# A change to a kernel

A Trainium2 kernel in raw Bass. Each change is traced through the code before it is run; then its result is given, and at the end why.

## The inputs

From the reference program:

~~~python
kernel_name = 'mk_gnn_preln_d2_gnn_r8_703ef8'
~~~

The reference program's inputs, by name, type and shape:

~~~text
x: float32 [6250, 256]
src: int32 [106250]
dst: int32 [106250]
edge_weight: float32 [106250]
L0_gnn_ln6_g: float32 [256]
L0_gnn_ln6_b: float32 [256]
L0_gnn_W6: float32 [256, 256]
L0_gnn_b6: float32 [256]
L0_gnn_ln7_g: float32 [256]
L0_gnn_ln7_b: float32 [256]
L0_gnn_W7: float32 [256, 256]
L0_gnn_b7: float32 [256]
L0_gnn_Wp: float32 [256, 256]
L0_gnn_bp: float32 [256]
L1_gnn_gat_W: float32 [256, 256]
L1_gnn_att_src: float32 [4, 64]
L1_gnn_att_dst: float32 [4, 64]
L1_gnn_gat_bias: float32 [256]
L1_gnn_prelu1_a: float32 [256]
L1_gnn_Wq: float32 [256, 256]
L1_gnn_bq: float32 [256]
L1_gnn_Wk: float32 [256, 256]
L1_gnn_bk: float32 [256]
L1_gnn_Wv: float32 [256, 256]
L1_gnn_bv: float32 [256]
L1_gnn_Wskip: float32 [256, 256]
L1_gnn_bskip: float32 [256]
L1_gnn_prelu2_a: float32 [256]
~~~

## The kernel

This version passes the check below. Parts that the changes do not touch are left out, as marked.

~~~python
from contextlib import ExitStack
import concourse.bass as bass
from concourse import mybir
F32 = mybir.dt.float32
I32 = mybir.dt.int32
I16 = mybir.dt.int16
ALU = mybir.AluOpType
ACT = mybir.ActivationFunctionType
P = 128
N = 6250
E = 106250
D = 256
H = 4
# ... lines 14 to 22 left out
RW = D + 1
AGW = 264
UW = 16
GW = UW * P
NGW = NC // UW
NBW = 4
QW = 4
RB = 32
NLOOP = 8
LN_EPS = 1e-5
BIG = 1.0e30
# ... lines 34 to 41 left out
class Tally:
    def __init__(self, eng, sem):
        self.eng, self.sem, self.base, self.k = eng, sem, 0, 0
    def at(self, base):
        self.base, self.k = base, 0
    def chain(self, ins):
        self.k += 1
        ins.then_inc(self.sem, 1)
        self.eng.wait_ge(self.sem, self.base + self.k)
        return ins
def load_pack(nc, m, eng, g):
    both = eng.value_load(m.ctw[0:1, bass.ds(g * TW + TW - 1, 1)]) & TABLE_BITS
# ... lines 54 to 65 left out
def hold(m, eng):
    eng.sem_inc(m.held[str(eng.engine)], 1)
# ... lines 68 to 74 left out
def prepare(nc, m, a):
# ... lines 76 to 83 left out
    with ExitStack() as c:
# ... lines 85 to 130 left out
        def _(pool):
# ... lines 132 to 136 left out
            nc.gpsimd.memset(m.ident[:], 0.0).then_inc(s_set, 1)
# ... lines 138 to 201 left out
        def _(dve):
# ... lines 203 to 343 left out
            y.chain(nc.vector.tensor_scalar(m.mk01[:, :, 1, 1:UW], lastE[:, :, 0:UW - 1][:, :, ::-1], -BIG, None, ALU.mult))
            for j, e in ((0, 0), (1, UW - 1)):
                y.chain(nc.vector.tensor_tensor(m.mkFL[:, :, j, :], rel, rel[:, :, e:e + 1].broadcast_to([P, NGW, UW]), ALU.not_equal))
            y.chain(nc.vector.tensor_scalar(m.mkFL[:], m.mkFL[:], -BIG, None, ALU.mult))
# ... lines 348 to 355 left out
            nc.vector.tensor_scalar(mks[:], mks[:], -1.0, BIG, ALU.add, ALU.mult).then_inc(s_seg, 1)
# ... lines 357 to 370 left out
        def _(pe):
# ... lines 372 to 385 left out
            for c_ in range(NCH):
                n_ = min(P, NC - c_ * P)
                to = psX[0:n_, c_ * P:c_ * P + P] if c_ < 4 else psD[0:n_, (c_ - 3) * P:(c_ - 2) * P]
                last = nc.tensor.transpose(to, m.relW[:, c_ * P:c_ * P + n_], m.ident[:])
# ... lines 390 to 395 left out
            with pe.If(total > 0):
                with pe.Fori(0, NGW) as g:
                    nwin, xb = load_wide(nc, m, pe, g, ("nwin", "xb"))
                    hold(m, pe)
                    with pe.If(nwin > 1):
                        with pe.Fori(1, nwin) as i:
# ... lines 402 to 416 left out
            nc.tensor.transpose(psD[:, 0:NT], disT[:], m.ident[0:NT, 0:NT]).then_inc(s_dT, 1)
# ... lines 418 to 427 left out
        def _(act):
# ... lines 429 to 434 left out
            def normalise(j, part_, kind, s_nm, s_nrm):
                act.wait_ge(s_nm, j + 1)
                for i in range(LB):
                    to = h[:, j * LB + i, :]
                    last = nc.scalar.activation(to, to, kind, scale=r[:, part_, i:i + 1], bias=nm[:, part_, i:i + 1])
# ... lines 440 to 470 left out
            for j in ON_ACT:
                for i in range(j * LB, j * LB + LB):
                    last = nc.scalar.activation(h[:, i, :], h[:, i, :], ACT.Copy, scale=dis[:, i:i + 1])
                last.then_inc(s_sca, 1)
            act.wait_ge(s_col, 16)
def gcn_layer(nc, m, tag, layer):
# ... lines 477 to 482 left out
    with ExitStack() as c:
        sb = lambda n, s, d=F32: c.enter_context(nc.sbuf_tensor(tag + n, s, d))
        sem = semaphores(nc, c, tag)
        psb = lambda n: c.enter_context(nc.psum_tensor(tag + n, [P, 512], F32))
        G = sb("G", [P, NBW, UW, D])
# ... lines 488 to 490 left out
        own, rec, xin = sb("own", [P, D]), sb("rec", [P, RW]), sb("xin", [P, D])
        res, dis = rec[:, 0:D], rec[:, D:RW]
        a, o1r, o2, nb, xb = sb("a", [P, D]), sb("o1", [P, RW]), sb("o2", [P, D]), sb("nb", [P, D]), sb("xb", [P, D])
# ... lines 494 to 496 left out
        ps, psT, psO, psP, psG = (psb(n) for n in ("ps", "psT", "psO", "psP", "psG"))
# ... lines 498 to 504 left out
        def _(pool):
            nc.gpsimd.memset(stage[:], 0.0).then_inc(s_zero, 1)
            for g in range(NGW):
# ... lines 508 to 510 left out
                for u in range(UW):
                    pool.indirect_dma_start(G[:, b, u, :], None, table, IOA(ap=m.srcI[:, g * UW + u:g * UW + u + 1],
                                                                            axis=0)).then_inc(s_g[b][u // QW], 16)
        @block.sync
        def _(sp):
# ... lines 516 to 539 left out
            with sp.Fori(0, NGW) as k:
# ... lines 541 to 544 left out
                with sp.If(nwin > 1):
                    with sp.Fori(1, nwin) as i:
# ... lines 547 to 552 left out
        def _(dve):
# ... lines 554 to 560 left out
            def node(n, between):
# ... lines 562 to 571 left out
                y.chain(nc.vector.scalar_tensor_tensor(o1, psO[:, 0:D], dis, bias, ALU.mult, ALU.add))
                if layer == 1:
                    y.chain(nc.vector.scalar_tensor_tensor(o1, o1, 0.0, res, ALU.max, ALU.add))
                    nc.vector.tensor_copy(o1r[:, D:RW], dis)
# ... lines 576 to 600 left out
            with dve.Fori(0, NGW) as k:
                nwin, past = load_pack(nc, m, dve, k)
                base = past + k
                with dve.Fori(0, nwin) as i:
# ... lines 605 to 621 left out
        def _(pe):
            def turn(n, src, ready, done):
                pe.wait_ge(ready, n + 1)
                hold(m, pe)
                nc.tensor.transpose(psT[:, 0:P], src[:, 0:P], m.ident[:])
                nc.tensor.transpose(psT[:, P:2 * P], src[:, P:2 * P], m.ident[:]).then_inc(done, 1)
# ... lines 628 to 632 left out
            def step(n, j):
                if j == 0:
                    turn(n, a, s_add, s_turn)
                if j == 1:
                    multiply(n, 0, psO, weight, D, s_lt, s_prod)
# ... lines 638 to 649 left out
            with pe.Fori(0, NGW // NBW) as t:
                for b in range(NBW):
                    nwin, past = load_pack(nc, m, pe, t * NBW + b)
                    base = past + (t * NBW + b)
                    with pe.Fori(0, nwin) as i:
                        w = base + i
                        for u in range(UW):
# ... lines 657 to 661 left out
                            if u == UW - 1:
                                pe.wait_ge(s_scol, w + 1)
                                nc.tensor.matmul(ps[0:1, 0:D], scol[:], stage[:], start=False, stop=False)
# ... lines 665 to 667 left out
                            last = nc.tensor.matmul(ps[:, 0:D], oh[:, u, :], G[:, b, u, :], start=(u == 0), stop=(u == UW - 1))
# ... lines 669 to 677 left out
        def _(act):
# ... lines 679 to 691 left out
            def result(n):
# ... lines 693 to 696 left out
                nc.scalar.activation(t3[:], psG[:, 0:AGW], ACT.Copy, scale=rd[:, 0:1]).then_inc(s_res, 1)
            act.wait_ge(s_zero, 1)
            act.sem_inc(s_ev, 1)
            with act.Fori(0, NGW) as k:
                nwin, past = load_pack(nc, m, act, k)
                base = past + k
                with act.Fori(0, nwin) as i:
# ... lines 704 to 707 left out
                    nc.scalar.activation(stage[:], ps[:, 0:D], ACT.Copy).then_inc(s_ev, 1)
# ... lines 709 to 715 left out
def gat_layer(nc, m):
# ... lines 717 to 720 left out
    with ExitStack() as c:
        sb = lambda n, s, d=F32: c.enter_context(nc.sbuf_tensor(tag + n, s, d))
        sem = semaphores(nc, c, tag)
        psb = lambda n, s: c.enter_context(nc.psum_tensor(tag + n, s, F32))
        G, Gp = sb("G", [P, NBW, UW, AGW]), sb("Gp", [P, 2, UW, AGW])
        oh, ohT = sb("oh", [P, 2, UW, P]), sb("ohT", [P, UW, P])
        relx, relz, scol, stage = sb("relx", [P, UW]), sb("relz", [P, UW]), sb("scol", [P, H]), sb("stage", [P, AGW])
        win, winx, mkr = sb("win", [P, 2, H]), sb("winx", [P, H]), sb("mkr", [H, 2, 3 * (P + 1)])
        relb = sb("relb", [P, 2, UW * P], I16)
        L, F, W, M, W2 = (sb(n, [P, H, UW]) for n in ("L", "F", "W", "M", "W2"))
        T, z, mkx = sb("T", [P, 2, H, UW]), sb("z", [P, H, UW + 1]), sb("mkx", [P, 2, H, UW])
        run, In, Lb, Out = sb("run", [H, P + 1]), sb("In", [H, P]), sb("Lb", [H, P + 1]), sb("Out", [H, P])
        pf, rec, e = sb("pf", [1, H]), sb("rec", [P, AGW]), sb("e", [P, 2, H])
        v, v2, t4, lt, q_ = sb("v", [P, D]), sb("v2", [P, D]), sb("t4r", [P, RW]), sb("lt", [P, 2, P]), sb("q", [P, RW])
        mx, ls, m2, ab, sm, rs = (sb(n, [P, H]) for n in ("mx", "ls", "m2", "ab", "sm", "rs"))
        psA, psP, ps, psN, psO, psR = (psb("psA", [P, 512]), psb("psP", [P, 512]), psb("ps", [P, 512]), psb("psN", [P, 512]),
                                       psb("psO", [P, 512]), psb("psR", [P, 512]))
        psW = psb("psW", [P, 512])
        psB = psR[:, 256:256 + 2 * H].rearrange("p (j h) -> p j h", j=2)
        psF = psR[:, 272:272 + H]
# ... lines 741 to 743 left out
        s_win = [sem(f"win{b}") for b in range(2)]
        s_rb = [sem(f"rb{b}") for b in range(2)]
        (s_zero, s_relx, s_oh, s_hT, s_pa, s_aq, s_pw, s_agx, s_ev, s_scol, s_pf, s_mkx, s_L, s_F, s_s1, s_rt, s_run, s_Lb, s_In,
         s_s2, s_cpy, s_bt, s_edge, s_W2, s_M, s_z, s_exp, s_lastM, s_gp, s_xch, s_xoh, s_xpa, s_xpu, s_xwin, s_own,
         s_node, s_ex, s_exn, s_e, s_used, s_red, s_x1, s_turn, s_lt, s_prod, s_res, s_st) = (sem(n) for n in (
             "zero", "relx", "oh", "hT", "pa", "aq", "pw", "agx", "ev", "scol", "pf", "mkx", "L", "F", "s1", "rt", "run", "Lb", "In",
             "s2", "cpy", "bt", "edge", "W2", "M", "z", "exp", "lastM", "gp", "xch", "xoh", "xpa", "xpu", "xwin", "own",
             "node", "ex", "exn", "e", "used", "red", "x1", "turn", "lt", "prod", "res", "st"))
        block = c.enter_context(nc.Block())
        heads = lambda t_: t_.rearrange("p u (h c) -> p u h c", h=H)
        uh = lambda t_: t_.rearrange("p h u -> p u h")
        flat = lambda t_: t_.rearrange("p h u -> p (h u)")
        cols = lambda t_, k: t_[:, bass.ds(k * UW, UW)]
        KN = 9
        def passes(eng, body):
            body(0, 0, 0, 0, None)
            with nc.Fori(0, (NGW - 1) // NLOOP, engines=bass.OrderedEngineSet([eng.engine]), hint_back_edge=True) as t:
                past = None
                for j in range(1, NLOOP + 1):
                    past = body(t * NLOOP + j, t * (NLOOP // NBW) + j // NBW, t * (NLOOP // 2) + j // 2, j % NBW, past)
            past = None
            for k in range((NGW - 1) // NLOOP * NLOOP + 1, NGW + 1):
                past = body(k, k // NBW, k // 2, k % NBW, past)
        def parts(k):
            if not isinstance(k, int):
# ... lines 769 to 771 left out
        def _(pool):
            nc.gpsimd.memset(run[:], -BIG)
            nc.gpsimd.memset(Lb[:], -BIG)
            nc.gpsimd.memset(t4[:], 1.0)
            nc.gpsimd.memset(stage[:], 0.0).then_inc(s_zero, 1)
            for g in range(NGW):
# ... lines 778 to 780 left out
                for u in range(UW):
                    pool.indirect_dma_start(G[:, b, u, :], None, m.t3, IOA(ap=m.srcI[:, g * UW + u:g * UW + u + 1],
                                                                           axis=0)).then_inc(s_g[b], 16)
        @block.sync
        def _(sp):
# ... lines 786 to 800 left out
            def window(k, r):
                d0, = load_wide(nc, m, sp, k, ("d0",))
                sp.dma_start(win[:, r, :], m.t3[bass.ds(d0, P), ROW:AGW]).then_inc(s_win[r], 16)
            def row_masks(k, r):
                sp.dma_start(mkr[:, r, :], m.rmask[bass.ds(k * (3 * (P + 1)), 3 * (P + 1))].partition_broadcast(H)).then_inc(s_mk[r], 16)
            def body(k, kq, kh, b, past):
# ... lines 807 to 812 left out
                if not isinstance(k, int) or k + 2 < NGW:
                    sp.wait_ge(s_pa, k + 1)
                    hold(m, sp)
                    window(k + 2, b % 2)
                if logits:
                    d0, = load_wide(nc, m, sp, k, ("d0",))
                    nwin, xb = load_pack(nc, m, sp, k)
                    with sp.If(nwin > 1):
                        with sp.Fori(1, nwin) as i:
# ... lines 822 to 824 left out
                if not isinstance(k, int) or k + 2 < NGW:
# ... lines 826 to 828 left out
                if agg:
# ... lines 830 to 833 left out
                    with sp.If(nwin > 1):
                        with sp.Fori(1, nwin) as i:
# ... lines 836 to 849 left out
        def _(dve):
            y = Tally(dve, s_node)
            def one_hot(k, b, q):
                if not (isinstance(k, int) and k < 2):
# ... lines 854 to 858 left out
            def turned_hot(b, value, q):
                dve.wait_ge(s_rb[b % 2], value)
                hold(m, dve)
                nc.vector.tensor_scalar(ohT[:, q * QW:q * QW + QW, :].rearrange("p u e -> p (u e)"),
                                        relb[:, b % 2, q * QW * P:(q + 1) * QW * P], m.iotap[:, 0:1], None,
                                        ALU.is_equal).then_inc(s_hT, 1)
            def extra_turned(b, i, fill):
                nc.vector.tensor_scalar(ohT[:].rearrange("p u e -> p (u e)"), relb[:, b % 2, :], m.steps[:, bass.ds(i, 1)],
# ... lines 867 to 869 left out
            def extra_hot(k, i, fill, ch):
                nc.vector.tensor_scalar(relz[:], cols(m.relW, k), m.steps[:, bass.ds(i, 1)], None, ALU.subtract).then_inc(s_xch, 1)
                dve.wait_ge(s_xch, ch + 1)
                for u in range(UW):
                    last = nc.vector.tensor_scalar(ohT[:, u, :], m.iota[:], relz[:, u:u + 1], None, ALU.is_equal)
# ... lines 875 to 878 left out
            def node_maxima(n):
# ... lines 880 to 886 left out
                y.chain(nc.vector.tensor_scalar(mx[:], sums[:, :, HC], 0.0, -BIG, ALU.is_equal, ALU.mult))
# ... lines 888 to 927 left out
            def logits_more(k, b, nwin, xb, xb1):
                hold(m, dve)
                with dve.If(nwin > 1):
                    with dve.Fori(1, nwin) as i:
# ... lines 932 to 936 left out
                        nc.vector.tensor_tensor(uh(L[:]), uh(L[:]), psA[:, 0:H * UW].rearrange("p (u h) -> p u h", h=H),
                                                ALU.add).then_inc(s_xpu, 1)
                        dve.wait_ge(s_xpu, xb + i)
                        hold(m, dve)
            def aggregate_more(k, nwin, xb, filled, scored):
                hold(m, dve)
                with dve.If(nwin > 1):
                    with dve.Fori(1, nwin) as i:
                        dve.wait_ge(s_agx, xb + i)
                        dve.wait_ge(s_pa, scored)
# ... lines 947 to 950 left out
            def weigh(b, q):
                us = slice(q * QW, q * QW + QW)
                part = lambda t_: heads(t_[:, :, 0:ROW])[:, us, :, 0:HC]
                nc.vector.tensor_tensor(part(Gp[:, b % 2]), part(G[:, b]), uh(p)[:, us].unsqueeze(3).broadcast_to([P, QW, H, HC]),
                                        ALU.mult).then_inc(s_gp, 1)
            def body(k, kq, kh, b, past):
# ... lines 957 to 963 left out
                if logits:
                    dve.wait_ge(s_g[b], kq * GL + GL)
                    dve.wait_ge(s_pa, k + 1)
                    hold(m, dve)
                    nc.vector.tensor_tensor(uh(L[:]), heads(G[:, b, :, 0:ROW])[:, :, :, HC],
                                            psA[:, 0:H * UW].rearrange("p (u h) -> p u h", h=H), ALU.add).then_inc(s_L, 1)
                if agg:
# ... lines 971 to 973 left out
                    nc.vector.tensor_scalar(scol[:], psF, m.rcolW[:, bass.ds(k - 1, 1)], None, ALU.mult).then_inc(s_scol, 1)
                if logits:
                    dve.wait_ge(s_L, k * 2 + 1)
                    logits_more(k, b, nwin, xb, xb1)
                    nc.vector.scalar_tensor_tensor(L[:], L[:], 0.2, L[:], ALU.mult, ALU.max).then_inc(s_L, 1)
# ... lines 979 to 982 left out
                if logits:
# ... lines 984 to 986 left out
                    nc.vector.tensor_tensor_scan(flat(F[:]), flat(mkx[:, 0]), flat(L[:]), -BIG, ALU.add, ALU.max).then_inc(s_F, 1)
                    dve.wait_ge(s_F, k + 1)
                    hold(m, dve)
                    nc.vector.tensor_tensor_scan(flat(W[:])[:, ::-1], flat(mkx[:, 1]), flat(F[:])[:, ::-1], -BIG,
# ... lines 991 to 999 left out
                if logits:
                    dve.wait_ge(s_mk[r], kh * 16 + 16)
                    dve.wait_ge(s_rt, k + 1)
                    hold(m, dve)
                    nc.vector.tensor_tensor_scan(run[:, 1:P + 1], mkr[:, r, 0:128], psR[0:H, P:2 * P], run[:, 0:1],
                                                 ALU.add, ALU.max).then_inc(s_run, 1)
                    nc.vector.tensor_tensor_scan(Lb[:, 0:P][:, ::-1], mkr[:, r, 129:257][:, ::-1], psR[0:H, 0:P][:, ::-1], -BIG,
# ... lines 1007 to 1009 left out
                    nc.vector.tensor_tensor(In[:], run[:, 0:P], mkr[:, r, 258:386], ALU.add).then_inc(s_In, 1)
                    dve.wait_ge(s_Lb, k + 1)
                    hold(m, dve)
                    nc.vector.tensor_tensor(Out[:], Lb[:, 1:P + 1], mkr[:, r, 259:387], ALU.add).then_inc(s_s2, 1)
                    dve.wait_ge(s_In, k + 1)
                    hold(m, dve)
                    nc.vector.tensor_copy(run[:, 0:1], run[:, P:P + 1]).then_inc(s_cpy, 1)
# ... lines 1017 to 1022 left out
                if logits:
# ... lines 1024 to 1026 left out
                    nc.vector.tensor_tensor(T[:], edge.unsqueeze(2).broadcast_to([P, 2, H, UW]),
                                            psB.unsqueeze(3).broadcast_to([P, 2, H, UW]), ALU.add).then_inc(s_edge, 1)
# ... lines 1029 to 1032 left out
                    nc.vector.tensor_tensor(W2[:], T[:, 0], W[:], ALU.max).then_inc(s_W2, 1)
# ... lines 1034 to 1039 left out
                    nc.vector.tensor_tensor(z[:, :, 0:UW], L[:], M[:], ALU.subtract)
                    nc.vector.tensor_tensor(z[:, :, UW], psB[:, 0], M[:, :, 0], ALU.subtract).then_inc(s_z, 1)
# ... lines 1042 to 1045 left out
                if logits:
                    if not (isinstance(k, int) and k < 2):
# ... lines 1048 to 1070 left out
        def _(pe):
            def score(k, kh, b, q):
# ... lines 1073 to 1076 left out
                for u in range(q * QW, q * QW + QW):
                    last = nc.tensor.matmul(psA[:, u * H:u * H + H], ohT[:, u, :], win[:, b % 2, :], start=True, stop=True)
                if q == NQ - 1:
                    last.then_inc(s_pa, 1)
            def node_turn(n):
                pe.wait_ge(s_x1, n * 2 + 2)
                hold(m, pe)
                for j in range(2):
                    last = nc.tensor.transpose(psN[:, j * P:j * P + P], t4[:, j * P:j * P + P], m.ident[:])
                last.then_inc(s_turn, 1)
            def node_multiply(n):
                pe.wait_ge(s_lt, n + 1)
                hold(m, pe)
                for j in range(2):
                    nc.tensor.matmul(psO[:, 0:RW], lt[:, j, :], m.wqk[:, j, :], start=(j == 0), stop=False)
                nc.tensor.matmul(psO[:, 0:RW], m.ones[0:1, :], m.bqk[:], start=False, stop=True).then_inc(s_prod, 1)
            def body(k, kq, kh, b, past):
# ... lines 1094 to 1099 left out
                def add(q):
# ... lines 1101 to 1105 left out
                    for u in range(q * QW, q * QW + QW):
                        if u == UW - 1:
                            pe.wait_ge(s_scol, k)
                            for h in range(H):
                                nc.tensor.matmul(ps[0:1, h * SW:h * SW + SW], scol[:, h:h + 1], stage[:, h * SW:h * SW + SW],
                                                 start=False, stop=False)
                        last = nc.tensor.matmul(ps[:, 0:AGW], oh[:, b1, u, :], Gp[:, b1, u, :], start=(u == 0), stop=(u == UW - 1))
                    last.then_inc(s_aq, 1)
                if agg:
                    pe.wait_ge(s_exp, k)
                    hold(m, pe)
                    nc.tensor.matmul(psF, m.ones[0:1, :], pf[:], start=True, stop=True).then_inc(s_pf, 1)
                nwin, xb = load_pack(nc, m, pe, k)
                if logits:
                    with pe.If(nwin > 1):
                        with pe.Fori(1, nwin) as i:
# ... lines 1122 to 1126 left out
                            for u in range(UW):
                                last = nc.tensor.matmul(psA[:, u * H:u * H + H], ohT[:, u, :], winx[:], start=True, stop=True)
# ... lines 1129 to 1131 left out
                if logits:
                    pe.wait_ge(s_s1, k + 1)
                    hold(m, pe)
                    nc.tensor.transpose(psR[0:H, 0:P], W[:, :, 0], m.ident[:])
                    nc.tensor.transpose(psR[0:H, P:2 * P], W[:, :, UW - 1], m.ident[:]).then_inc(s_rt, 1)
# ... lines 1137 to 1139 left out
                if logits:
                    pe.wait_ge(s_s2, k + 1)
                    hold(m, pe)
                    nc.tensor.transpose(psB[:, 0], In[:], m.ident[0:H, 0:H])
                    nc.tensor.transpose(psB[:, 1], Out[:], m.ident[0:H, 0:H]).then_inc(s_bt, 1)
# ... lines 1145 to 1147 left out
                if logits:
                    for j in range(3):
                        nc.tensor.matmul(psW[:], m.ident[:], m.rows[:, 0:2, :], start=True, stop=True)
# ... lines 1151 to 1153 left out
                if agg:
                    with pe.If(nwin1 > 1):
                        with pe.Fori(1, nwin1) as i:
# ... lines 1157 to 1159 left out
                            for u in range(UW):
                                last = nc.tensor.matmul(ps[:, 0:AGW], ohT[:, u, :], Gp[:, b1, u, :], start=(u == 0), stop=(u == UW - 1))
# ... lines 1162 to 1172 left out
        def _(act):
# ... lines 1174 to 1177 left out
            def node_own(n):
                act.wait_ge(s_e, n + 1)
                hold(m, act)
                for h in range(H):
                    last = nc.scalar.activation(v2[:, h * HC:h * HC + HC], rec[:, h * SW:h * SW + HC], ACT.Copy, scale=e[:, 1, h:h + 1])
                last.then_inc(s_used, 1)
            def node_evict(n):
                act.wait_ge(s_turn, n + 1)
                hold(m, act)
                nc.scalar.activation(lt[:].rearrange("p j e -> p (j e)"), psN[:, 0:D], ACT.Copy).then_inc(s_lt, 1)
            def node_result(n):
# ... lines 1189 to 1191 left out
                nc.scalar.activation(q_[:], psO[:, 0:RW], ACT.Copy).then_inc(s_res, 1)
            def finish(n):
                act.wait_ge(s_red, n + 1)
                hold(m, act)
                nc.scalar.activation(stage[:], ps[:, 0:AGW], ACT.Copy).then_inc(s_ev, 1)
# ... lines 1197 to 1199 left out
            def body(k, kq, kh, b, past):
# ... lines 1201 to 1214 left out
                if logits:
# ... lines 1216 to 1221 left out
                    if not (isinstance(k, int) and k < 2):
# ... lines 1223 to 1230 left out
                if agg:
                    node_evict(n1)
                    node_result(n1)
                    with act.If(nwin1 > 1):
                        with act.Fori(1, nwin1) as i:
# ... lines 1236 to 1247 left out
            base, = load_wide(nc, m, act, NGW, ("base",))
            node_exp(base)
            node_own(base)
            node_evict(base)
            node_result(base)
def transformer_layer(nc, m):
    tag = "g4_"
    LD, ST, NQ = 32, 16, UW // QW
    GL = QW * 16
    with ExitStack() as c:
        sb = lambda n, s, d=F32: c.enter_context(nc.sbuf_tensor(tag + n, s, d))
        sem = semaphores(nc, c, tag)
        psb = lambda n, s: c.enter_context(nc.psum_tensor(tag + n, s, F32))
        G = sb("G", [P, NBW, UW, RW])
        oh, ohT, ohx = sb("oh", [P, 4, UW, P]), sb("ohT", [P, UW, P]), sb("ohx", [P, UW, P])
        relx, relz, scol, stage = sb("relx", [P, 2, UW]), sb("relz", [P, UW]), sb("scol", [P, 2]), sb("stage", [P, RW])
        win, winx, junk = sb("win", [P, 2, RW]), sb("winx", [P, RW]), sb("junk", [P, 2, RW])
        mkr = sb("mkr", [1, 2, 3 * (P + 1)])
        relb = sb("relb", [P, 4, UW * P], I16)
        L, p = sb("L", [P, 2, UW]), sb("p", [P, 2, UW + 1])
        F, W, W2, M, Lp = (sb(n, [P, UW]) for n in ("F", "W", "W2", "M", "Lp"))
        T, z = sb("T", [P, 2, UW]), sb("z", [P, UW + 1])
        run, In, Lb, Out = sb("run", [1, P + 1]), sb("In", [1, P]), sb("Lb", [1, P + 1]), sb("Out", [1, P])
        own, xa, an, lt, sa = sb("own", [P, D]), sb("xa", [P, D]), sb("an", [P, RW]), sb("lt", [P, 4, P]), sb("sa", [RB + 1, P])
        v, o, rs = sb("v", [P, D]), sb("o", [P, D]), sb("rs", [P, 1])
        psA, ps, psN, psO, psR = (psb("psA", [P, 2, 512]), psb("ps", [P, 2, 512]), psb("psN", [P, 512]),
                                   psb("psO", [P, 512]), psb("psR", [P, 512]))
        psB, psF = psR[:, 256:258], psR[:, 272:273]
        s_g = [[sem(f"gath{b}{q}") for q in range(NQ)] for b in range(NBW)]
        s_mk = [sem(f"mk{b}") for b in range(2)]
        s_win = [sem(f"win{b}") for b in range(2)]
        s_rb = [sem(f"rb{b}") for b in range(4)]
        (s_zero, s_relx, s_oh, s_hT, s_pa, s_pu, s_aq, s_ok, s_agx, s_ev, s_scol, s_pf, s_F, s_s1, s_rt, s_run, s_Lb, s_In,
         s_s2, s_cpy, s_bt, s_edge, s_W2, s_M, s_z, s_exp, s_gp, s_xch, s_xoh, s_xop, s_xpa, s_xpu, s_xwin, s_own,
         s_sum, s_x1, s_turn, s_lt, s_prod, s_out, s_res, s_st) = (sem(n) for n in (
             "zero", "relx", "oh", "hT", "pa", "pu", "aq", "ok", "agx", "ev", "scol", "pf", "F", "s1", "rt", "run", "Lb", "In",
             "s2", "cpy", "bt", "edge", "W2", "M", "z", "exp", "gp", "xch", "xoh", "xop", "xpa", "xpu", "xwin", "own",
             "sum", "x1", "turn", "lt", "prod", "out", "res", "st"))
        block = c.enter_context(nc.Block())
        cols = lambda t_, k: t_[:, bass.ds(k * UW, UW)]
        def passes(eng, body):
            past = None, None
            for k in range(3):
                past = past[1], body(k, k // NBW, k // 2, k % NBW, past[0])
            with nc.Fori(0, (NGW - 4) // NLOOP, engines=bass.OrderedEngineSet([eng.engine]), hint_back_edge=True) as t:
                past = None, None
                for j in range(3, 3 + NLOOP):
                    past = past[1], body(t * NLOOP + j, t * (NLOOP // NBW) + j // NBW, t * (NLOOP // 2) + j // 2, j % NBW, past[0])
            past = None, None
            for k in range((NGW - 4) // NLOOP * NLOOP + 3, NGW + 2):
                past = past[1], body(k, k // NBW, k // 2, k % NBW, past[0])
        def parts(k):
            if not isinstance(k, int):
                return True, True, True, True
            return k < NGW, 1 <= k <= NGW, k >= 2, k + 1 < NGW
        group = lambda k: min(k, NGW) if isinstance(k, int) else k
        @block.gpsimd
        def _(pool):
            nc.gpsimd.memset(run[:], -BIG)
            nc.gpsimd.memset(Lb[:], -BIG)
# ... lines 1308 to 1312 left out
            for g in range(NGW):
# ... lines 1314 to 1316 left out
                for u in range(UW):
                    if g >= NBW and u % QW == 0:
                        pool.wait_ge(s_aq, (g - NBW) * NQ + u // QW + 1)
                    pool.indirect_dma_start(G[:, b, u, :], None, m.t4, IOA(ap=m.srcI[:, g * UW + u:g * UW + u + 1],
                                                                           axis=0)).then_inc(s_g[b][u // QW], 16)
        @block.sync
        def _(sp):
# ... lines 1324 to 1336 left out
            def window(k, r):
                d0, = load_wide(nc, m, sp, k, ("d0",))
                sp.dma_start(win[:, r, :], m.qk[bass.ds(d0, P), :]).then_inc(s_win[r], 16)
            def places(k, b):
                sp.dma_start(relb[:, b % 4, :], m.relrow[bass.ds(k * (UW * P), UW * P)].partition_broadcast(P)).then_inc(s_rb[b % 4], 16)
            def body(k, kq, kh, b, past):
                logits, chain, agg, lead = parts(k)
                if lead:
                    if not (isinstance(k, int) and k < 3):
# ... lines 1346 to 1348 left out
                    if agg or chain:
                        sp.wait_ge(s_pa, k * UW)
                        hold(m, sp)
                    window(k + 1, (b + 1) % 2)
                if logits:
# ... lines 1354 to 1356 left out
                    sp.dma_start(mkr[:, b % 2, :], m.rmask[bass.ds(k * (3 * (P + 1)), 3 * (P + 1))]
# ... lines 1358 to 1360 left out
                    with sp.If(nwin > 1):
                        with sp.Fori(1, nwin) as i:
# ... lines 1363 to 1365 left out
                if agg:
# ... lines 1367 to 1370 left out
                    with sp.If(nwin > 1):
                        with sp.Fori(1, nwin) as i:
# ... lines 1373 to 1384 left out
        def _(dve):
            def hot(b, u):
                return nc.vector.tensor_scalar(oh[:, b % 4, u, :], m.iota[:], relx[:, b % 2, u:u + 1], None, ALU.is_equal)
            def turned_hot(b, value, q):
                dve.wait_ge(s_rb[b % 4], value)
                hold(m, dve)
                nc.vector.tensor_scalar(ohT[:, q * QW:q * QW + QW, :].rearrange("p u e -> p (u e)"),
# ... lines 1392 to 1398 left out
            def extra_hot(k, i, fill, ch):
                nc.vector.tensor_scalar(relz[:], cols(m.relW, k), m.steps[:, bass.ds(i, 1)], None, ALU.subtract).then_inc(s_xch, 1)
                dve.wait_ge(s_xch, ch + 1)
                for u in range(UW):
                    last = nc.vector.tensor_scalar(ohx[:, u, :], m.iota[:], relz[:, u:u + 1], None, ALU.is_equal)
                last.then_inc(s_xoh, 1)
                dve.wait_ge(s_xoh, fill + 1)
                hold(m, dve)
            def dot(b, u, into, counter):
                nc.vector.tensor_tensor_reduce(out=junk[:, u % 2, :], in0=G[:, b, u, :], in1=psA[:, u % 2, 0:RW], scale=1.0, scalar=0.0,
                                               op0=ALU.mult, op1=ALU.add, accum_out=into[:, u:u + 1]).then_inc(counter, 1)
            def node_sum(n):
                dve.wait_ge(s_ev, n + 1)
                hold(m, dve)
                nc.vector.tensor_scalar(rs[:], stage[:, D:RW], 1e-16, None, ALU.add).then_inc(s_sum, 1)
            def node_inverse(n):
                dve.wait_ge(s_sum, n * 2 + 1)
                hold(m, dve)
# ... lines 1417 to 1421 left out
            def node_halves(n):
# ... lines 1423 to 1426 left out
                nc.vector.scalar_tensor_tensor(v[:], psO[:, 0:D], 0.0, m.row("prelu2"), ALU.min, ALU.mult)
                nc.vector.scalar_tensor_tensor(o[:], psO[:, 0:D], 0.0, xa[:], ALU.max, ALU.add).then_inc(s_out, 1)
# ... lines 1429 to 1438 left out
            def logits_more(k, b, nwin, xb, xb2):
                hold(m, dve)
                with dve.If(nwin > 1):
                    with dve.Fori(1, nwin) as i:
                        dve.wait_ge(s_agx, xb2 + 1)
                        hold(m, dve)
                        extra_turned(b, i, xb + xb2 + i - 1)
                        e0 = xb + i - 1
                        for u in range(UW):
                            dve.wait_ge(s_xpa, e0 * UW + u + 2)
                            if u >= 2:
                                dve.wait_ge(s_xpu, e0 * (UW + 1) + u - 1)
                            dot(b, u, Lp, s_xpu)
                        dve.wait_ge(s_xpu, e0 * (UW + 1) + UW)
                        hold(m, dve)
                        nc.vector.tensor_tensor(L[:, b % 2], L[:, b % 2], Lp[:], ALU.add).then_inc(s_xpu, 1)
                        dve.wait_ge(s_xpu, e0 * (UW + 1) + UW + 1)
                        hold(m, dve)
            def aggregate_more(k, nwin, xb, filled):
                hold(m, dve)
                with dve.If(nwin > 1):
                    with dve.Fori(1, nwin) as i:
# ... lines 1461 to 1463 left out
                        node_all(xb + k + i)
                        hold(m, dve)
            def row_forward(k, r, kh):
                dve.wait_ge(s_mk[r], kh * 16 + 16)
                dve.wait_ge(s_rt, k + 1)
                if not (isinstance(k, int) and k == 0):
                    dve.wait_ge(s_cpy, k)
                hold(m, dve)
                nc.vector.tensor_tensor_scan(run[:, 1:P + 1], mkr[:, r, 0:128], psR[0:1, P:2 * P], run[:, 0:1],
                                             ALU.add, ALU.max).then_inc(s_run, 1)
            def row_backward(r):
                nc.vector.tensor_tensor_scan(Lb[:, 0:P][:, ::-1], mkr[:, r, 129:257][:, ::-1], psR[0:1, 0:P][:, ::-1], -BIG,
                                             ALU.add, ALU.max).then_inc(s_Lb, 1)
            def row_ends(k, r):
                dve.wait_ge(s_run, k + 1)
                hold(m, dve)
                nc.vector.tensor_tensor(In[:], run[:, 0:P], mkr[:, r, 258:386], ALU.add).then_inc(s_In, 1)
                dve.wait_ge(s_Lb, k + 1)
                hold(m, dve)
                nc.vector.tensor_tensor(Out[:], Lb[:, 1:P + 1], mkr[:, r, 259:387], ALU.add).then_inc(s_s2, 1)
                dve.wait_ge(s_In, k + 1)
                hold(m, dve)
                nc.vector.tensor_copy(run[:, 0:1], run[:, P:P + 1]).then_inc(s_cpy, 1)
            def edges(k):
                dve.wait_ge(s_bt, k + 1)
                hold(m, dve)
                nc.vector.tensor_tensor(T[:], m.mkFL[:, bass.ds(k, 1)].rearrange("p a j u -> p (a j) u"),
                                        psB.unsqueeze(2).broadcast_to([P, 2, UW]), ALU.add).then_inc(s_edge, 1)
            def maxima(k):
                dve.wait_ge(s_edge, k + 1)
                hold(m, dve)
                nc.vector.tensor_tensor(W2[:], T[:, 0], W[:], ALU.max).then_inc(s_W2, 1)
# ... lines 1496 to 1498 left out
            def differences(k, r):
                dve.wait_ge(s_M, k + 1)
                if not (isinstance(k, int) and k == 0):
                    dve.wait_ge(s_exp, k)
                hold(m, dve)
                nc.vector.tensor_tensor(z[:, 0:UW], L[:, r], M[:], ALU.subtract)
                nc.vector.tensor_tensor(z[:, UW:UW + 1], psB[:, 0:1], M[:, 0:1], ALU.subtract).then_inc(s_z, 1)
            def carry_column(k, r):
                dve.wait_ge(s_pf, k + 1)
                hold(m, dve)
                nc.vector.tensor_scalar(scol[:, r:r + 1], psF, m.rcolW[:, bass.ds(k, 1)], None, ALU.mult).then_inc(s_scol, 1)
            def body(k, kq, kh, b, past):
# ... lines 1511 to 1522 left out
                for u in range(UW):
                    q = u // QW
                    if logits:
                        if u % QW == 0:
                            dve.wait_ge(s_g[b][q], kq * GL + GL)
                        dve.wait_ge(s_pa, k * UW + u + 1)
                        if u >= 2:
                            dve.wait_ge(s_pu, k * UW + u - 1)
                        dot(b, u, L[:, r], s_pu)
                    if lead:
                        if u % QW == 0 and not (isinstance(k, int) and k < 3):
                            dve.wait_ge(s_aq, (k - 3) * NQ + q + 1)
                            hold(m, dve)
                        last = hot(b + 1, u)
                        if u % QW == QW - 1:
                            last.then_inc(s_oh, 1)
                    if agg and u == 1:
# ... lines 1540 to 1567 left out
                if logits:
                    dve.wait_ge(s_pu, k * UW + UW)
                    hold(m, dve)
                    logits_more(k, b, nwin, xb, xb2)
                    nc.vector.tensor_tensor_scan(F[:], m.mk01[:, bass.ds(k, 1), 0].rearrange("p a u -> p (a u)"), L[:, r], -BIG,
# ... lines 1573 to 1575 left out
                    nc.vector.tensor_tensor_scan(W[:, ::-1], m.mk01[:, bass.ds(k, 1), 1].rearrange("p a u -> p (a u)"), F[:, ::-1], -BIG,
# ... lines 1577 to 1595 left out
        def _(pe):
            def node_turn(n):
# ... lines 1598 to 1600 left out
                for j, src in enumerate((an, an, own, own)):
                    nc.tensor.transpose(psN[:, j * P:j * P + P], src[:, (j % 2) * P:(j % 2) * P + P], m.ident[:])
                nc.tensor.transpose(psO[0:1, 256:256 + P], an[:, D:RW], m.ident[:]).then_inc(s_turn, 1)
            def node_multiply(n):
                pe.wait_ge(s_lt, n + 1)
                hold(m, pe)
                for j in range(4):
                    nc.tensor.matmul(psO[:, 0:D], lt[:, j, :], (m.wv, m.wsk)[j // 2][:, j % 2, :], start=(j == 0), stop=False)
                nc.tensor.matmul(psO[:, 0:D], sa[:], m.bvs[:], start=False, stop=True).then_inc(s_prod, 1)
            def body(k, kq, kh, b, past):
                logits, chain, agg, lead = parts(k)
                b2, r, r1 = (b - 2) % NBW, b % 2, (b - 1) % 2
                nwin2, xb2, n2 = 1, 0, 0
                if agg:
                    nwin2, xb2 = past or load_pack(nc, m, pe, k - 2)
                    n2 = xb2 + (k - 2)
                nwin, xb = load_pack(nc, m, pe, group(k))
                def score(u):
                    if u % QW == 0:
                        pe.wait_ge(s_hT, k * NQ + u // QW + 1)
                    if u >= 2 or not (isinstance(k, int) and k == 0):
                        pe.wait_ge(s_pu, k * UW + u - 1)
                    nc.tensor.matmul(psA[:, u % 2, 0:RW], ohT[:, u, :], win[:, r, :], start=True, stop=True).then_inc(s_pa, 1)
                def add(u):
                    if u % QW == 0:
                        pe.wait_ge(s_gp, (k - 2) * NQ + u // QW + 1)
                    if u == UW - 1:
                        pe.wait_ge(s_ev, n2 + 1)
                        hold(m, pe)
                        pe.wait_ge(s_scol, k - 1)
                        nc.tensor.matmul(ps[0:1, r, 0:RW], scol[:, b % 2:b % 2 + 1], stage[:], start=False, stop=False)
                    last = nc.tensor.matmul(ps[:, r, 0:RW], oh[:, b2, u, :], G[:, b2, u, :], start=(u == 0), stop=(u == UW - 1))
                    if u % QW == QW - 1:
                        last.then_inc(s_aq, 1)
                def row_turn():
                    pe.wait_ge(s_s1, k)
                    hold(m, pe)
                    nc.tensor.transpose(psR[0:1, 0:P], W[:, 0:1], m.ident[:])
                    nc.tensor.transpose(psR[0:1, P:2 * P], W[:, UW - 1:UW], m.ident[:]).then_inc(s_rt, 1)
                def row_back():
                    pe.wait_ge(s_s2, k)
                    hold(m, pe)
                    nc.tensor.transpose(psB[:, 0:1], In[:], m.ident[0:1, 0:1])
                    nc.tensor.transpose(psB[:, 1:2], Out[:], m.ident[0:1, 0:1]).then_inc(s_bt, 1)
                def carry_factor():
                    pe.wait_ge(s_exp, k)
                    hold(m, pe)
                    nc.tensor.matmul(psF, m.ones[0:1, :], p[0:1, r1, UW:UW + 1], start=True, stop=True).then_inc(s_pf, 1)
# ... lines 1649 to 1669 left out
                if logits:
                    with pe.If(nwin > 1):
                        with pe.Fori(1, nwin) as i:
# ... lines 1673 to 1676 left out
                            for u in range(UW):
                                if u >= 2:
                                    pe.wait_ge(s_xpu, e0 * (UW + 1) + u - 1)
                                    hold(m, pe)
                                nc.tensor.matmul(psA[:, u % 2, 0:RW], ohx[:, u, :], winx[:], start=True, stop=True).then_inc(s_xpa, 1)
                            pe.wait_ge(s_xpu, e0 * (UW + 1) + UW)
                            hold(m, pe)
                if agg:
                    with pe.If(nwin2 > 1):
                        with pe.Fori(1, nwin2) as i:
# ... lines 1687 to 1691 left out
                            for u in range(UW):
                                last = nc.tensor.matmul(ps[:, r, 0:RW], ohx[:, u, :], G[:, b2, u, :], start=(u == 0), stop=(u == UW - 1))
# ... lines 1694 to 1703 left out
        def _(act):
            def node(n):
                act.wait_ge(s_turn, n + 1)
                hold(m, act)
                nc.scalar.activation(lt[:].rearrange("p j e -> p (j e)"), psN[:], ACT.Copy)
                nc.scalar.activation(sa[0:1, :], psO[0:1, 256:256 + P], ACT.Copy).then_inc(s_lt, 1)
            def finish(n, r):
                act.wait_ge(s_x1, n + 1)
                hold(m, act)
                nc.scalar.activation(stage[:], ps[:, r, 0:RW], ACT.Copy).then_inc(s_ev, 1)
            def weigh(us, src, r, s_to):
                for u in us:
                    last = nc.scalar.activation(src[:, u, :], src[:, u, :], ACT.Copy, scale=p[:, r, u:u + 1])
# ... lines 1717 to 1719 left out
            def body(k, kq, kh, b, past):
# ... lines 1721 to 1729 left out
                if chain:
                    act.wait_ge(s_z, k)
                    if not (isinstance(k, int) and k < 3):
# ... lines 1733 to 1745 left out
                if agg:
                    with act.If(nwin2 > 1):
                        with act.Fori(1, nwin2) as i:
# ... lines 1749 to 1761 left out
def build(nc, a, out):
    with ExitStack() as c:
# ... lines 1764 to 1766 left out
        m.ident, m.ones, m.iota = sb("ident", [P, P]), sb("ones", [P, P]), sb("iota", [P, P])
# ... lines 1768 to 1775 left out
        m.row = lambda n: m.rows[:, m.ROWS.index(n), :]
# ... lines 1777 to 1779 left out
        m.h0, m.x1 = dram("h0", (NW, RW)), dram("x1", (NW, RW))
        m.wsum, m.degd = dram("wsum", (NGW * P,)), dram("degd", (NP,))
        m.t3, m.t4, m.qk = dram("t3", (NW, AGW)), dram("t4", (NW, RW)), dram("qk", (NW, RW))
        m.rmask = dram("rmask", (NGW * 3 * (P + 1),))
        m.relrow = nc.dram_tensor("relrow", (NCH * P * P,), I16, kind="Internal").ap()
        m.held = {str(e.engine): c.enter_context(nc.semaphore(f"held{k}"))
# ... lines 1786 to 1796 left out
def kernel(**inputs):
    import numpy as np
    import concourse.bacc as bacc
    from concourse.bass_utils import run_bass_kernel_spmd as run
# ... lines 1801 to 1809 left out
    after = per(dst[2:], UW - 1).copy()
# ... lines 1811 to 1831 left out
    return run(nc, [ins], core_ids=[0]).results[0]["out"][:N]
~~~

## The check

Each version is built for the chip and then run in the instruction-level simulator with its race detector on. The run must end, and the outputs must be finite and agree with the reference within bounds. A version can fail by a data race, a semaphore race, a deadlock, NaN or inf, wrong values, a read of memory that it has not written, or a refusal by the build. The simulator fills memory that was never written with NaN and refuses most reads of bytes that still belong to an earlier tile.

## Change 1, to the kernel above

~~~diff
--- before.py
+++ after.py
@@ -1253,6 +1253,7 @@
 def transformer_layer(nc, m):
     tag = "g4_"
     LD, ST, NQ = 32, 16, UW // QW
+    NA = 4
     GL = QW * 16
     with ExitStack() as c:
         sb = lambda n, s, d=F32: c.enter_context(nc.sbuf_tensor(tag + n, s, d))
@@ -1270,9 +1271,9 @@
         run, In, Lb, Out = sb("run", [1, P + 1]), sb("In", [1, P]), sb("Lb", [1, P + 1]), sb("Out", [1, P])
         own, xa, an, lt, sa = sb("own", [P, D]), sb("xa", [P, D]), sb("an", [P, RW]), sb("lt", [P, 4, P]), sb("sa", [RB + 1, P])
         v, o, rs = sb("v", [P, D]), sb("o", [P, D]), sb("rs", [P, 1])
-        psA, ps, psN, psO, psR = (psb("psA", [P, 2, 512]), psb("ps", [P, 2, 512]), psb("psN", [P, 512]),
-                                   psb("psO", [P, 512]), psb("psR", [P, 512]))
-        psB, psF = psR[:, 256:258], psR[:, 272:273]
+        psA, ps, psN, psO = psb("psA", [P, NA, 512]), psb("ps", [P, 2, 512]), psb("psN", [P, 512]), psb("psO", [P, 512])
+        psR0, psR1 = psA[0:1, 0, 260:260 + P], psA[0:1, 1, 260:260 + P]
+        psB, psF = psA[:, 2, 260:262], psA[:, 3, 260:261]
         s_g = [[sem(f"gath{b}{q}") for q in range(NQ)] for b in range(NBW)]
         s_mk = [sem(f"mk{b}") for b in range(2)]
         s_win = [sem(f"win{b}") for b in range(2)]
@@ -1404,8 +1405,8 @@
                 last.then_inc(s_xoh, 1)
                 dve.wait_ge(s_xoh, fill + 1)
                 hold(m, dve)
-            def dot(b, u, into, counter):
-                nc.vector.tensor_tensor_reduce(out=junk[:, u % 2, :], in0=G[:, b, u, :], in1=psA[:, u % 2, 0:RW], scale=1.0, scalar=0.0,
+            def dot(b, u, a, into, counter):
+                nc.vector.tensor_tensor_reduce(out=junk[:, u % 2, :], in0=G[:, b, u, :], in1=psA[:, a, 0:RW], scale=1.0, scalar=0.0,
                                                op0=ALU.mult, op1=ALU.add, accum_out=into[:, u:u + 1]).then_inc(counter, 1)
             def node_sum(n):
                 dve.wait_ge(s_ev, n + 1)
@@ -1448,7 +1449,7 @@
                             dve.wait_ge(s_xpa, e0 * UW + u + 2)
                             if u >= 2:
                                 dve.wait_ge(s_xpu, e0 * (UW + 1) + u - 1)
-                            dot(b, u, Lp, s_xpu)
+                            dot(b, u, u % 2, Lp, s_xpu)
                         dve.wait_ge(s_xpu, e0 * (UW + 1) + UW)
                         hold(m, dve)
                         nc.vector.tensor_tensor(L[:, b % 2], L[:, b % 2], Lp[:], ALU.add).then_inc(s_xpu, 1)
@@ -1469,10 +1470,10 @@
                 if not (isinstance(k, int) and k == 0):
                     dve.wait_ge(s_cpy, k)
                 hold(m, dve)
-                nc.vector.tensor_tensor_scan(run[:, 1:P + 1], mkr[:, r, 0:128], psR[0:1, P:2 * P], run[:, 0:1],
+                nc.vector.tensor_tensor_scan(run[:, 1:P + 1], mkr[:, r, 0:128], psR1, run[:, 0:1],
                                              ALU.add, ALU.max).then_inc(s_run, 1)
             def row_backward(r):
-                nc.vector.tensor_tensor_scan(Lb[:, 0:P][:, ::-1], mkr[:, r, 129:257][:, ::-1], psR[0:1, 0:P][:, ::-1], -BIG,
+                nc.vector.tensor_tensor_scan(Lb[:, 0:P][:, ::-1], mkr[:, r, 129:257][:, ::-1], psR0[:, ::-1], -BIG,
                                              ALU.add, ALU.max).then_inc(s_Lb, 1)
             def row_ends(k, r):
                 dve.wait_ge(s_run, k + 1)
@@ -1528,7 +1529,7 @@
                         dve.wait_ge(s_pa, k * UW + u + 1)
                         if u >= 2:
                             dve.wait_ge(s_pu, k * UW + u - 1)
-                        dot(b, u, L[:, r], s_pu)
+                        dot(b, u, u % NA, L[:, r], s_pu)
                     if lead:
                         if u % QW == 0 and not (isinstance(k, int) and k < 3):
                             dve.wait_ge(s_aq, (k - 3) * NQ + q + 1)
@@ -1618,9 +1619,9 @@
                 def score(u):
                     if u % QW == 0:
                         pe.wait_ge(s_hT, k * NQ + u // QW + 1)
-                    if u >= 2 or not (isinstance(k, int) and k == 0):
-                        pe.wait_ge(s_pu, k * UW + u - 1)
-                    nc.tensor.matmul(psA[:, u % 2, 0:RW], ohT[:, u, :], win[:, r, :], start=True, stop=True).then_inc(s_pa, 1)
+                    if u >= NA or not (isinstance(k, int) and k == 0):
+                        pe.wait_ge(s_pu, k * UW + u - NA + 1)
+                    nc.tensor.matmul(psA[:, u % NA, 0:RW], ohT[:, u, :], win[:, r, :], start=True, stop=True).then_inc(s_pa, 1)
                 def add(u):
                     if u % QW == 0:
                         pe.wait_ge(s_gp, (k - 2) * NQ + u // QW + 1)
@@ -1635,8 +1636,8 @@
                 def row_turn():
                     pe.wait_ge(s_s1, k)
                     hold(m, pe)
-                    nc.tensor.transpose(psR[0:1, 0:P], W[:, 0:1], m.ident[:])
-                    nc.tensor.transpose(psR[0:1, P:2 * P], W[:, UW - 1:UW], m.ident[:]).then_inc(s_rt, 1)
+                    nc.tensor.transpose(psR0, W[:, 0:1], m.ident[:])
+                    nc.tensor.transpose(psR1, W[:, UW - 1:UW], m.ident[:]).then_inc(s_rt, 1)
                 def row_back():
                     pe.wait_ge(s_s2, k)
                     hold(m, pe)
~~~

### Trace

1. The hunks in order.
 - `NA = 4` is added.
 - `psA` grows from `[P, 2, 512]` to `[P, NA, 512]` and `psR` goes away. `psR0` and `psR1` become columns 260:388 of partition 0 in `psA` banks 0 and 1. `psB` becomes columns 260:262 of bank 2, and `psF` becomes column 260 of bank 3.
 - `dot` takes a slot argument `a`.
 - `logits_more` passes `u % 2`.
 - `row_forward` reads `psR1`, and `row_backward` reads `psR0[:, ::-1]`.
 - The main loop's `dot` passes `u % NA`.
 - `score` waits for `k * UW + u - NA + 1` and writes bank `u % NA`.
 - `row_turn` writes `psR0` and `psR1`. `row_back`, `carry_factor`, `edges`, `differences` and `carry_column` follow through the names `psB` and `psF`.

2. PSUM space. Before: 2 + 2 + 1 + 1 + 1 = 7 banks. After: 4 + 2 + 1 + 1 = 8. The Trainium skill, "PSUM — Partial Sum Buffer", gives 8 banks of 2 KiB. Each of these tensors takes whole banks, so the set fits exactly. The tensors are opened in this layer's own ExitStack.

3. Columns. `RW = D + 1 = 257`, so a score covers 0:257 of a bank, bytes 0 to 1027. `psR0` covers 260:388, bytes 1040 to 1551. `psB` ends at column 262 and `psF` at 261. No bytes overlap, and every output stays within one bank. The shapes match: `psR0` is [1,128], as were the old slices; `psB` is [P,2] and `psF` is [P,1]. Each scan still has one PSUM tensor input, so the operands are legal.

4. Does the score wait protect the slot? Slot `u % 4` was last read by dot `k*16 + u - 4`, whose completion brings `s_pu` to `k*16 + u - 3`. The new wait is exactly that.
 - k=0: u=0..3 have no wait; u=4 waits 1; u=15 waits 12.
 - k=1: u=0 waits 13, which is the dot of u=12 in group 0, bank 0.
 - k=5, u=2: waits 79, the dot with index 78, u=14 of group 4, bank 2.
 - A last group such as k=NGW-1 follows the same formula.

 The dot reads `u % NA`, the slot that was written. The score/dot exchange alone closes.

5. Extra windows. PE writes `psA[:, u % 2, 0:RW]`, and the DVE dot passes `u % 2`, so they match. DVE reaches `logits_more` after `s_pu >= k*UW+UW`, so the main dots are finished. Its `extra_turned` follows that point. The waits before PE's extra matmuls are in omitted lines. The extra loop ends on both engines at `s_xpu >= e0*(UW+1)+UW`. The dot's wait `e0*UW+u+2` is one above the bare count; its initial offset lies in omitted code and the change leaves it alone.

6. Accumulation bits. Could a score with `start=True` in bank 1 damage the values in `psR1`? The PSUM page says that such a matmul clears bits over the bank and quadrants and leaves the data. Every user of `psA` is either a one-matmul group with start and stop or a transpose, so no open partial sum is lost. Values survive; this suspicion closes.

7. Does anything keep two engines off the same bank? The PSUM page says that TensorE writing and VectorE reading one bank × quadrant together raise a collision even at disjoint columns. Previously the row transposes and scans were in the separate bank `psR`. Now `row_turn` has only:
 - `pe.wait_ge(s_s1, k)`
 - `hold(m, pe)`

 It then writes banks 0 and 1. Here `s_s1 >= k` reports the backward scan of group k-1. It says nothing about the dots of group k, which read `psA[:, u % 4, 0:RW]` in the same banks and in quadrant 0.

8. Could placement among the scores close it? The calls are in omitted lines 1649 to 1669, so any placement has to be considered. Let v be the last score into bank 1 issued ahead of `row_turn`, for example u=5. For the transpose into `psR1` to miss its dot, dot(5) must already be done. The gate that proves this is the one for score(9), `s_pu >= k*16+6`, or that of a later score such as u=10, waiting `k*16+7`. A later score on another bank does not help unless its index is at least 9. If score(9) itself precedes the transpose, dot(9) becomes the unfinished reader and the same question returns.

9. The reverse direction. `row_forward` waits for `s_mk`, `s_rt` and `s_cpy`, then reads `psR1` in bank 1. The next bank-1 score after `row_turn`, say score(9), waits only for dot(5). If dot(5) was finished before `row_turn`, that wait is already satisfied and PE may write bank 1 during the scan. If dot(5) was not finished, the transpose itself may meet dot(5). Within a steady score stream, the `s_pu` gates cannot cover both sides. Only an additional wait on the scan or a full stop could, and the diff adds none.

10. The same shape recurs in banks 2 and 3. `edges` and `differences` read `psB` in bank 2 after `s_bt` and `s_M`, while scores with u%4=2 may be written. `carry_column` reads `psF` in bank 3 after `s_pf`, while scores with u%4=3 run up to four ahead. `row_back` waits for `s_s2` and writes bank 2. Deeper lookahead widens the overlap.

11. Hang check. The relaxed score wait asks for less than before: at k=1, u=0 it is 13 against 15. No increment was removed. The change adds no wait, so no new cycle appears.

12. Weighing. Space, columns, slot counts, stale data and deadlock close. The unordered same-bank accesses in steps 7 to 10 do not close on the printed waits. The remaining uncertainty is the omitted call order and any waits in it. The forecast is a PSUM bank conflict reported as a data race, first around group 1, when the chain of group 0 meets the scores and dots of group 1.

Verdict before the run: it fails with a data race (chance of passing: 21 in 100).

### Result

The version failed with a data race.

~~~text
PsumBankConflict: PSUM bank conflict (core 0): DVE READ(g4_psA) and the earlier PE WRITE(g4_psA) both use PSUM bank 0, partitions 0-31, and nothing orders them: the earlier instruction is PE instruction #5418 and engine DVE is only synchronized with PE instructions through #5414.
Prior Instruction I-32557 :  PE Matmult out=[dt.float32@g4_psA_set+260:[[2048, 1], [1, 128]]] in=[dt.float32@ident_set:[[128, 128], [1, 128]], dt.float32@g4_W_set:[[16, 128], [1, 1]]] start_tensor_calc=True stop_tensor_calc=True is_transpose=True tile_size=(128, 32) tile_position=(0, 0) 
Current Instruction I-26997 : DVE TENSOR_TENSOR_REDUCE wait:S[g4_pa]>=17 out=[dt.float32@g4_junk_set:[[514, 128], [1, 257]], dt.float32@g4_L_set+16:[[32, 128], [1, 1]]] in=[dt.float32@g4_G_set+4112:[[16448, 128], [1, 257]], dt.float32@g4_psA_set:[[2048, 128], [1, 257]], 0, 1] isa_opcode=174 verify=True op_name=TENSOR_TENSOR_REDUCE rd1_en=True subdim=0 shape=CustomDveShape.TTSS imm2=0.0 row=1 perf_max=0 stateful=False 
~~~

## Trying a fix

Step 7 found this. The PE write at `g4_psA+260` is `row_turn` writing `psR0`; the DVE read waiting for `g4_pa` 17 is dot 0 of group 1, both in bank 0. Separating `psR` costs one bank, so three score slots remain within eight.

~~~diff
--- before.py
+++ after.py
@@ -1254,5 +1254,5 @@
     tag = "g4_"
     LD, ST, NQ = 32, 16, UW // QW
-    NA = 4
+    NA = 3
     GL = QW * 16
     with ExitStack() as c:
@@ -1273,6 +1273,7 @@
         v, o, rs = sb("v", [P, D]), sb("o", [P, D]), sb("rs", [P, 1])
         psA, ps, psN, psO = psb("psA", [P, NA, 512]), psb("ps", [P, 2, 512]), psb("psN", [P, 512]), psb("psO", [P, 512])
-        psR0, psR1 = psA[0:1, 0, 260:260 + P], psA[0:1, 1, 260:260 + P]
-        psB, psF = psA[:, 2, 260:262], psA[:, 3, 260:261]
+        psR = psb("psR", [P, 512])
+        psR0, psR1 = psR[0:1, 0:P], psR[0:1, P:2 * P]
+        psB, psF = psR[:, 256:258], psR[:, 272:273]
         s_g = [[sem(f"gath{b}{q}") for q in range(NQ)] for b in range(NBW)]
         s_mk = [sem(f"mk{b}") for b in range(2)]
@@ -1621,5 +1622,5 @@
                         pe.wait_ge(s_hT, k * NQ + u // QW + 1)
                     if u >= NA or not (isinstance(k, int) and k == 0):
-                        pe.wait_ge(s_pu, k * UW + u - NA + 1)
+                        pe.wait_ge(s_pu, k * UW + max(u - NA + 1, 0))
                     nc.tensor.matmul(psA[:, u % NA, 0:RW], ohT[:, u, :], win[:, r, :], start=True, stop=True).then_inc(s_pa, 1)
                 def add(u):
~~~

Scores share no bank with the row chain, and PSUM totals 3 + 2 + 1 + 1 + 1 = 8 banks. Three does not divide 16, so scores 15 and 0 both use slot 0; `max` makes score 0 wait for every dot of the previous group. Inside a group, the wait still covers the slot's last dot. The remaining risk is an ordering in left-out lines that relied on the old two-slot waits, or a stall at the group boundary; both look unlikely. Chance of passing: 88 in 100.

The patched version passed the check.

The run confirms that the row chain in its own `psR` bank and three score slots fit and are ordered in the simulator; the patched version was not run on a chip. The patch cures the fault. It gives up the fourth slot and the packing into `psA`, and score 0 now waits for all sixteen earlier dots, which its reused slot needs. The forecast's "both look unlikely" was a guess about left-out lines.

## Why change 1 failed

The deciding rule is in the Trainium skill, "PSUM — Partial Sum Buffer": two engines must be kept apart per bank × quadrant, not per address. Before the change, the separate `psR` tensor kept the row chain out of the score banks, so no wait between them was needed.

A chip could be harmed too, whenever the two accesses overlap in time: that page measured `PSUM_COLLISION`, and wrong read data, for a TensorE write against a VectorE access.

The trace in hindsight. The forecast was right. Step 7 decided it, and step 12 placed it correctly, at group 1 against the chain of group 0. Steps 5, 8 and 9 contain false statements. Step 5 says that the extra loop ends on both engines at `s_xpu >= e0*(UW+1)+UW`: that is PE's last wait, while DVE goes on to add `Lp` and ends at `e0 * (UW + 1) + UW + 1`. Step 8 says that dot(5) must already be done for the transpose to miss it, and step 9 that the gates cannot cover both sides without a new wait or a full stop. Both forget that DVE runs in order and that `row_forward` waits for `s_rt`: a dot issued after that wait follows the transposes, and a score gated on a dot issued after both scans follows the scans. With `row_turn` between score(5) and score(6), and both scans between dot(1) and dot(4), the existing waits would order banks 0 and 1. The message shows that the actual call order does not do this for dot(0).

Steps 7 to 9 rested on left-out lines: the call order of `row_turn` and the `s_s1` increment are not printed. Step 8 worked through bank 1 with dot(5), while the message names bank 0 and dot(0); the kind of conflict is the same. Step 5's remark on the initial offset of `s_xpa` is also a guess. The result settles the doubt of step 12, whether omitted waits order the pair: they do not. Step 10's pairs of scores with the reads of `psB` and `psF` in banks 2 and 3 are likely, but no run reported them; the patched version removes them, since `psB` and `psF` leave `psA`.

To carry over. When small PSUM results are moved into the spare columns of a bank that another stream reads or writes, check the waits for every pair of different engines per bank and 32-partition quadrant, because disjoint columns give no protection.
